# A change to a kernel

A Trainium2 kernel in raw Bass. Each change is traced through the code before it is run; then its result is given, and at the end why.

## The inputs

From the reference program:

~~~python
kernel_name = 'mk_gps_d2_gnn_r8_e9a270'
~~~

The reference program's inputs, by name, type and shape:

~~~text
x: float32 [1250, 512]
src: int32 [21250]
dst: int32 [21250]
L0_gnn_Wl1: float32 [512, 512]
L0_gnn_bl1: float32 [512]
L0_gnn_Wr1: float32 [512, 512]
L0_gnn_Wl2: float32 [512, 512]
L0_gnn_bl2: float32 [512]
L0_gnn_Wr2: float32 [512, 512]
L0_mix_Wq: float32 [512, 512]
L0_mix_Wk: float32 [512, 512]
L0_mix_Wv: float32 [512, 512]
L0_mix_W1: float32 [512, 512]
L0_mix_W2: float32 [512, 512]
L0_ffn_Wg: float32 [512, 8]
L0_ffn_bg: float32 [8]
L0_ffn_W1: float32 [8, 512, 256]
L0_ffn_b1: float32 [8, 256]
L0_ffn_W2: float32 [8, 256, 512]
L0_ffn_b2: float32 [8, 512]
L1_gnn_W1: float32 [512, 1024]
L1_gnn_b1: float32 [1024]
L1_gnn_W2: float32 [1024, 512]
L1_gnn_b2: float32 [512]
L1_mix_W_qk: float32 [1024, 512]
L1_ffn_ln_g: float32 [512]
L1_ffn_ln_b: float32 [512]
L1_ffn_Wq: float32 [512, 512]
L1_ffn_Wk: float32 [512, 512]
L1_ffn_Wv: float32 [512, 512]
L1_ffn_Wo: float32 [512, 512]
L1_ffn_qn_g: float32 [64]
L1_ffn_kn_g: float32 [64]
L1_ffn_gate_W: float32 [512, 8]
L1_ffn_gate_b: float32 [8]
L1_ffn_W1: float32 [8, 512, 256]
L1_ffn_b1: float32 [8, 256]
L1_ffn_W2: float32 [8, 256, 512]
L1_ffn_b2: float32 [8, 512]
~~~

## The kernel

This version passes the check below. Parts that the changes do not touch are left out, as marked.

~~~python
from contextlib import ExitStack
import concourse.bass as bass
from concourse import mybir
F32 = mybir.dt.float32
F32R = mybir.dt.float32r
BF16 = mybir.dt.bfloat16
F16 = mybir.dt.float16
I32 = mybir.dt.int32
ALU = mybir.AluOpType
ACT = mybir.ActivationFunctionType
AX_X = mybir.AxisListType.X
N = 1250
D = 512
TILE = 125
NT = N // TILE
FB = D // 128
# ... lines 17 to 21 left out
WIN = 128
LASTWIN = N - WIN
SETS, ST, SPAN = 34, 5, 48
LASTSPAN = N - SPAN
# ... lines 26 to 32 stand in the diff
def build(nc, x, src, dst, L0_gnn_Wl1, L0_gnn_bl1, L0_gnn_Wr1, L0_gnn_Wl2, L0_gnn_bl2, L0_gnn_Wr2,
          L0_mix_Wq, L0_mix_Wk, L0_mix_Wv, L0_mix_W1, L0_mix_W2,
          L0_ffn_Wg, L0_ffn_bg, L0_ffn_W1, L0_ffn_b1, L0_ffn_W2, L0_ffn_b2,
          L1_gnn_W1, L1_gnn_b1, L1_gnn_W2, L1_gnn_b2, L1_mix_W_qk,
# ... lines 37 to 40 left out
    with ctx:
        def at(name, shape, dt, offset):
            return nc.alloc_sbuf_tensor_at(name, shape, dt, offset=offset)
# ... lines 44 to 48 left out
        class Pair:
            def __init__(self, name, shape, offset, size=None, lo_at=None):
                size = lo_at - offset if lo_at else size or 4 * width(shape[1:])
                self.hi = at(name + "_hi", shape, F32R, offset)
                self.hi32 = AsF32(self.hi)
                self.lo = at(name + "_lo", shape, F32R, offset + size)
                self.lo32 = at(name + "_was", shape, F32, offset + size)
# ... lines 56 to 62 left out
        SLOT = 20480
        S = [A0 + 50016 + SLOT * k for k in range(6)]
# ... lines 65 to 68 left out
        ident = at("ident", [128, 128], F32, M0 + 5024)
# ... lines 70 to 78 left out
        ones2 = at("ones2", [128, 8], F32, m + 960)
        flags = at("flags", [1, 24], I32, m + 992)
        zero = at("zero", [128, 8], F32, m + 1088)
        xn = Pair("xn", [125, NT, D], S[0], SLOT)
        xnT = Pair("xnT", [128, FB, N], S[2], SLOT)
# ... lines 84 to 97 left out
        WB = Pair("WB", [128, FB, D], WB0)
# ... lines 99 to 149 left out
        X1 = at("X1", [125, NT, D], F32, S[5])
# ... lines 151 to 161 left out
        before = at("before", [125, E, E], F32, r0 + 1664)
# ... lines 163 to 166 left out
        owner = at("owner", [125, SLOTS, E - 1], F32, r0 + 2752)
# ... lines 168 to 170 left out
        xs = [at(f"xs{r}", [128, D], F32, S[3] + 9216 + 2048 * r) for r in range(NXS)]
# ... lines 172 to 176 left out
        slotM = at("slotM", [125, NT, SLOTS], F32, S[3] + 16576)
# ... lines 178 to 180 left out
        ids = at("ids", [125, NT], F32, S[3] + 20224)
        idxF = at("idxF", [128, SLOTS], F32, S[3] + 20288)
        idx = at("idx", [128, SLOTS], mybir.dt.uint32, S[3] + 20384)
        over16 = at("over16", [125, NT, SLOTS - 1], F32, S[3] + 14336)
# ... lines 185 to 198 stand in the diff
        bgB = [at(f"bgB{s}", [125, E], F32, GT_[s] + 4352) for s in range(2)]
        iota8 = at("iota8", [125, E], F32, GT_[0] + 4384)
        lgt = [at(f"lgt{s}", [125, NT, E], F32, GT_[s] + 4416) for s in range(2)]
        ex = [at(f"ex{s}", [125, NT, E], F32, GT_[s] + 4736) for s in range(2)]
        cand = at("cand", [125, NT, E], F32, GT_[0] + 5056)
        gred = [at(f"gred{s}", [125, 4, NT], F32, (S[3] + 20064, GT_[1] + 5376)[s]) for s in range(2)]
# ... lines 205 to 214 stand in the diff
        zT = Pair("zT", [128, FB, N], S[2], SLOT)
        h1T = Pair("h1T", [128, FB, N], S[1], lo_at=S[5])
        y3 = Pair("y3", [125, NT, D], S[4], lo_at=S[0])
        xg = [at(f"xg{r}", [125, D], F32, (S[1], S[1] + 2048, S[1] + 16384, S[1] + 18432)[r]) for r in range(WIDE)]
# ... lines 219 to 222 left out
        hxT = Pair("hxT", [128, FB, N], S[2], SLOT)
# ... lines 224 to 248 left out
        WT = {k: dram("WT_" + k, (D, D)) for k in torch_w}
        Xn = dram("x_rows", (N + 1, D))
        Ys = dram("y_slots", (SLOTS * 128, D))
# ... lines 252 to 255 left out
        def sem(name):
            return ctx.enter_context(nc.semaphore(name))
# ... lines 258 to 264 left out
        unit_in = [sem("unit_in0"), sem("unit_in1")]
        wr1_in = sem("wr1_in")
        unit_hi, unit_ready = sem("unit_hi"), sem("unit_ready")
        x_in = [sem(f"x_in{r}") for r in range(WIDE)]
        x_out = [sem(f"x_out{r}") for r in range(WIDE)]
        ln_var, ln_std, ln_xnf, ln_hi = sem("ln_var"), sem("ln_std"), sem("ln_xnf"), sem("ln_hi")
# ... lines 271 to 276 left out
        wt_out = [sem("wt_out0"), sem("wt_out1")]
# ... lines 278 to 281 left out
        pair_hi, pair_lo = sem("pair_hi"), sem("pair_lo")
# ... lines 283 to 294 left out
        w_hi = [sem(f"w{m + 1}_hi") for m in range(2)]
        w_ready = [sem(f"w{m + 1}_ready") for m in range(2)]
        bias_placed = sem("bias_placed")
        x2_sum, xn2_lo = sem("x2_sum"), sem("xn2_lo")
# ... lines 299 to 310 stand in the diff
        y3_hi, y3_ready = sem("y3_hi"), sem("y3_ready")
        x3_sum = sem("x3_sum")
        hx_hi, hx_ready = sem("hx_hi"), sem("hx_ready")
# ... lines 314 to 323 left out
        def plan(key, bank_):
            uses[bank_] += 1
            assert key not in place
            place[key] = (bank_, uses[bank_])
        ring_at = [0]
        def plan_ring(keys, ring=tuple(range(BANKS))):
            for key in keys:
                plan(key, ring[ring_at[0] % len(ring)])
                ring_at[0] += 1
# ... lines 333 to 363 left out
        ring_at[0] = 0
# ... lines 365 to 368 left out
        def still_made(eng, g):
            if g in BY_DVE:
                eng.wait_ge(still_by_dve, BY_DVE.index(g) + 1)
# ... lines 372 to 379 left out
        plan(("lg", 0), 7)
        ring_at[0] = 0
        for i in range(NT + 1):
            if i < NT:
                plan_ring([("a2", i)], (0, 1, 2, 3, 4, 5, 6))
            if i >= 1:
                plan_ring([("xt", 1, i - 1)], (0, 1, 2, 3, 4, 5, 6))
        ring_at[0] = 0
# ... lines 388 to 394 stand in the diff
        UNITS += [("Wqk1", 1), ("Wqk0", 0), ("gW1a", 1), ("gW2a", 0), ("gW1b", 1), ("gW2b", 0)]
        UNITS += [("aWv", 1), ("aWq", 0), ("aWk", 1)]
        WIDE_STAGES = ["xn", "xm0", "xa3", "xm1"]
        X_LOADS = ["x", "xmix", "xr2", "xq", "xa3", "xm1"]
        X_STORES = ["xmix", "xn", "xm0", "xq", "xa3", "xm1"]
        PARTS = [[i for i in range(NT) if i * WIDE // NT == r] for r in range(WIDE)]
        def plan_moe(s):
# ... lines 402 to 411 left out
            for b in range(BANKS):
                uses[b] += 4 * (PAIRS - 1)
            hd(7)
# ... lines 415 to 428 stand in the diff
            if g > 0:
                plan_ring([(k, i) for i in (2 * g - 2, 2 * g - 1) for k in ("dn", "mx")])
        plan_ring([("z", f, c) for f in range(FB) for c in range(3)])
# ... lines 432 to 434 left out
        for i in range(NT + 3):
            if i < NT:
                plan_ring([("a3", i)])
            if 2 <= i < NT + 2:
                plan_ring([("xt", 4, i - 2)])
# ... lines 440 to 497 left out
        ring_at[0] = 0
# ... lines 499 to 513 left out
        def bank(key):
            return PS[:, place[key][0], :]
        def completed(eng, key, later=0):
            b, n = place[key]
            eng.wait_ge(filled[b], later + n)
        def carried(eng, key, later=0):
            b, n = place[key]
            eng.wait_ge(drained[b], later + n)
        def drain(ins, key):
            ins.then_inc(drained[place[key][0]], 1)
        def natural(w):
            return w.rearrange("(b p) n -> p b n", p=128)
# ... lines 526 to 543 left out
        def x_stored(eng, key):
            r, n = out_no[key]
            eng.wait_ge(x_out[r], 16 * n)
        unit_no, landed = {}, [0, 0]
# ... lines 548 to 552 left out
        def unit_split(eng, name):
            eng.wait_ge(unit_ready, unit_no[name][2])
# ... lines 555 to 560 left out
        def _(sp):
# ... lines 562 to 566 left out
            sp.dma_start(rawk[:], natural(L0_mix_Wk)).then_inc(rawk_in, 16)
# ... lines 568 to 578 left out
            for i in range(2, NT):
                sp.wait_ge(ln_xnf, i - 1)
                load_x(("x", i), xin, i)
                if i == 2:
                    sp.dma_start(W1p.lo32[:], natural(L0_mix_W1)).then_inc(unit_in[0], 16)
                    sp.dma_start(raw2[:], natural(L0_mix_W2)).then_inc(raw2_in, 16)
                elif i == 3:
                    sp.dma_start(Wvp.lo32[:], natural(L0_mix_Wv)).then_inc(unit_in[1], 16)
                elif i == 4:
                    load_vectors()
                elif i == 5:
                    sp.dma_start(rawq[:], natural(L0_mix_Wq)).then_inc(rawq_in, 16)
            def load_raw(n):
                sp.dma_start(wraw[n % 2][:], natural(torch_w[names[n]])).then_inc(wraw_in[n % 2], 16)
            def store_transpose(n):
# ... lines 594 to 597 left out
                sp.dma_start(natural(WT[names[n]]), wout[n % 2][:]).then_inc(wt_out[n % 2], 16)
# ... lines 599 to 603 left out
            def load_unit(name, view):
                region = unit_no[name][0]
                sp.dma_start((WA, WB)[region].lo32[:], view).then_inc(unit_in[region], 16)
# ... lines 607 to 615 left out
            def load_transposed(name):
                n = names.index(name)
                sp.wait_ge(wt_out[n % 2], 16 * (n // 2 + 1))
                load_unit(name, natural(WT[name]))
# ... lines 620 to 622 left out
            for i in range(NT + 1):
# ... lines 624 to 632 left out
                if i >= 1:
# ... lines 634 to 640 left out
                    if i == NT - 1:
                        completed(sp, ("q", NT - 1))
                        sp.wait_ge(wt_out[1], 16)
                        sp.dma_start(WB.lo32[:], natural(WT["Wr1"])).then_inc(wr1_in, 16)
# ... lines 645 to 661 left out
            sp.dma_start(WgP[0].lo32[:], natural(L0_ffn_Wg)).then_inc(moe_in[0], 16)
# ... lines 663 to 680 left out
            for e in range(E):
                sp.dma_start(W2all[:, e, :, :], natural(L0_ffn_W2[e])).then_inc(moe_placed, 16)
            xnv = Xn[0:N, :].rearrange("(t p) d -> t p d", p=TILE)
            for i in range(NT):
                r, n = out_no[("xn", i)]
                sp.wait_ge(ln_xnf, lnno[(1, i)] + 1)
# ... lines 687 to 697 left out
            completed(sp, ("a2", NT - 1))
            for e in range(E):
                sp.dma_start(W1all[:, e, :, :], natural(L0_ffn_W1[e])).then_inc(moe_placed, 16)
# ... lines 701 to 716 stand in the diff
            for i in range(NT - WIDE, NT):
                x_stored(sp, ("xm0", i))
            for i in range(NT + 1):
                if i < NT:
                    if i >= 2:
                        x_stored(sp, ("xq", i - 2))
# ... lines 723 to 726 left out
                if i == NT - 1:
                    completed(sp, ("q2", NQ - 1, FB - 1))
                    load_unit("gW2a", natural(L1_gnn_W2[0:D, :]))
            completed(sp, ("h1", 0, FB - 1, 2))
            load_unit("gW1b", natural(L1_gnn_W1[:, D:2 * D]))
            completed(sp, ("yy", 0, NT - 1))
            load_unit("gW2b", natural(L1_gnn_W2[D:2 * D, :]))
            completed(sp, ("h1", 1, FB - 1, 2))
            load_unit("aWv", natural(L1_ffn_Wv))
# ... lines 736 to 738 left out
            stream("xa3", "xq", xev, xfv, xg, lambda i: sp.wait_ge(x3_sum, i + 1),
                   lambda i: sp.wait_ge(ln_xnf, lnno[(3, i)] + 1))
# ... lines 741 to 743 left out
            sp.dma_start(Wo.lo32[:], natural(L1_ffn_Wo)).then_inc(wo_in, 16)
# ... lines 745 to 749 left out
            sp.dma_start(WgP[1].lo32[:], natural(L1_ffn_gate_W)).then_inc(moe_in[1], 16)
# ... lines 751 to 766 left out
        def _(pool):
# ... lines 768 to 787 left out
            def split(name):
                region, landed_, _ = unit_no[name]
                pair = unit_pair(name)
                pool.wait_ge(unit_in[region], landed_)
                rounded(pair).then_inc(unit_hi, 1)
                pool.wait_ge(unit_hi, unit_no[name][2])
                pool.tensor_tensor(pair.lo[:], pair.lo32[:], pair.hi32[:], ALU.subtract).then_inc(unit_ready, 1)
# ... lines 795 to 819 left out
            def split_gate_weights(s):
                pool.wait_ge(moe_in[s], 48)
                for n, pair in enumerate((WgP[s], b2P[s])):
                    rounded(pair).then_inc(wg_hi, 1)
                    pool.wait_ge(wg_hi, n + 1)
                    pool.tensor_tensor(pair.lo[:], pair.lo32[:], pair.hi32[:], ALU.subtract).then_inc(wg_ready, 1)
            def split_experts(s):
                def part(e, e_, m):
# ... lines 828 to 832 left out
                    pool.tensor_tensor(pair.lo[:], pair.lo32[:], pair.hi32[:], ALU.subtract).then_inc(w_ready[m], 1)
# ... lines 834 to 857 left out
            for i in range(NT - WIDE, NT):
                x_stored(pool, ("xn", i))
            for n in range(SLOTS):
                if n >= NXS:
                    completed(pool, ("xA", n - NXS))
                pool.indirect_dma_start(out=xs[n % NXS][:], out_offset=None, in_=Xn[:],
                                        in_offset=bass.IndirectOffsetOnAxis(ap=idx[:, n:n + 1], axis=0))\
                    .then_inc(rows_in[n % NXS], 16)
            def x_plus_acc(s, i):
                carried(pool, ("eo", s, 6, i))
# ... lines 868 to 905 stand in the diff
                    .then_inc(xs_whole, 1)
            for name in ("gW1a", "gW2a", "gW1b", "gW2b", "aWv", "aWq", "aWk"):
                split(name)
# ... lines 909 to 980 left out
        def _(act):
            def hi(key, dst_, src_):
                completed(act, key)
                act_his.append(key)
                act.activation(dst_, src_, ACT.Copy).then_inc(hi_done, 1)
            def ln_sqrt(s, i):
                n = lnno[(s, i)]
                st = LNS[n % 2]
                act.wait_ge(ln_var, n + 1)
                act.activation(st[:, 9:10], st[:, 8:9], ACT.Sqrt).then_inc(ln_std, 1)
            def ln_T_hi(s, i, T):
                key = ("xt", s, i)
                hi(key, T.hi[:, :, i * TILE:(i + 1) * TILE],
                   bank(key)[:, 0:FB * TILE].rearrange("p (b n) -> p b n", b=FB))
            def work_hi(key):
# ... lines 996 to 998 left out
                elif key[0] == "mi":
                    b = key[1]
                    act.wait_ge(mi_sum, b + 1)
                    act.activation(MI.hi[:, b, :], MI.lo32[:, b, :], ACT.Copy).then_inc(mi_hi, 1)
# ... lines 1003 to 1005 left out
            for i in range(NT + 1):
                if i + 1 < NT:
                    ln_sqrt(0, i + 1)
                if i < NT:
                    act.wait_ge(ln_xnf, i + 1)
                    act.activation(xn.hi[:, i, :], xnf[i % 2][:], ACT.Copy).then_inc(ln_hi, 1)
# ... lines 1012 to 1015 left out
            def k_exp(b):
# ... lines 1017 to 1020 left out
                for c, (o, w) in enumerate(CH):
                    drain(act.activation(kT[b % 2][:, o:o + w], bank(("k", b, c))[:, 0:w], ACT.Exp,
# ... lines 1023 to 1026 left out
            def context_hi(b):
                carried(act, ("cx", b))
                act.activation(ctxp.hi[:, b, :], cxt[:], ACT.Copy).then_inc(cx_hi, 1)
            k_exp(0)
            for b in range(FB):
# ... lines 1032 to 1047 left out
                drain(act.activation(c1f[:], bank(("c1", b)), ACT.Copy), ("c1", b))
            c1_turned(FB - 1)
            def q_exp(i):
# ... lines 1051 to 1054 left out
                drain(act.activation(qe[i % 2][:], bank(("q", i))[0:TILE, :], ACT.Exp,
# ... lines 1056 to 1058 left out
            for i in range(NT):
                if i + 1 < NT:
                    q_exp(i + 1)
                for key in torch_after(i):
# ... lines 1063 to 1065 left out
                    if n >= 2 and ib == 0:
                        act.wait_ge(wt_out[n % 2], 16 * (n // 2))
                    drain(act.activation(wout[n % 2][:, ib, :], bank(key), ACT.Copy), key)
# ... lines 1069 to 1072 left out
            act.activation(AT[:, 0:4, :], zero[0:TILE, 0:1].broadcast_to((TILE, 4 * N))
                           .rearrange("p (j n) -> p j n", j=4), ACT.Copy).then_inc(at_zero, 1)
            act.wait_ge(wt_out[0], 16 * 3)
            act.wait_ge(wt_out[1], 16 * 3)
# ... lines 1077 to 1107 left out
            def pair_high():
                act.wait_ge(wr1_in, 16)
                act.activation(WB.hi[:], WB.lo32[:], ACT.Copy).then_inc(pair_hi, 1)
# ... lines 1111 to 1134 left out
            for f in range(FB):
                for c, (o, w) in enumerate(CH):
                    n += 1
                    act.wait_ge(a1_sum, n)
                    act.activation(hT.hi[:, f, o:o + w], hT.lo32[:, f, o:o + w], ACT.Relu).then_inc(a1_hi, 1)
# ... lines 1140 to 1153 left out
            def gate_exp(s):
                act.wait_ge(lg_less, s + 1)
                act.activation(ex[s][:], lgt[s][:], ACT.Exp).then_inc(lg_exp, 1)
            def acc_starts(s):
                for c, (o, w) in enumerate(CH):
                    hi(("gt", s, c), gT[s].hi[:, o:o + w], bank(("gt", s, c))[0:E, 0:w])
                for i in range(NT):
                    key = ("ac", s, i)
                    completed(act, key)
                    drain(act.activation(acc[:, i, :], bank(key)[0:TILE, :], ACT.Copy), key)
# ... lines 1164 to 1182 left out
            for n in range(SLOTS + 3):
                if n < SLOTS:
# ... lines 1185 to 1188 left out
                    drain(act.activation(xsT[n % 2][:], bank(key).rearrange("p (b n) -> p b n", b=FB), ACT.Copy), key)
                if 0 <= n - 2 < SLOTS:
                    m = n - 2
                    key = ("xC", m)
                    completed(act, key)
                    if m >= 2:
# ... lines 1195 to 1223 stand in the diff
            def q_exps(g, f):
                act.wait_ge(q_min, g * FB + f + 1)
                q_ = q2[g % 2].lo32[:, f, :]
                act.activation(q_, q_, ACT.Exp).then_inc(q_exped, 1)
            def q_his(g, f):
                carried(act, ("q2", g, f))
                act.activation(q2[g % 2].hi[:, f, :], q2[g % 2].lo32[:, f, :], ACT.Copy).then_inc(q_hi, 1)
            for g in range(NQ):
# ... lines 1232 to 1236 left out
                for i in (2 * g, 2 * g + 1):
                    act.wait_ge(xs_scaled, i + 1)
                    act.activation(xn2.hi[:, i, :], xn2.lo32[:, i, :], ACT.Copy).then_inc(xs_hi, 1)
            for n, (f, c) in enumerate(HX):
                o, w = CH[c]
                carried(act, ("z", f, c))
                act.activation(zT.hi[:, f, o:o + w], zT.lo32[:, f, o:o + w], ACT.Copy).then_inc(z_hi, 1)
            x_stored(act, ("xq", NT - 2))
            x_stored(act, ("xq", NT - 1))
            for hf in range(2):
                for f, c in HX:
# ... lines 1248 to 1254 left out
                    act.activation(h1T.hi[:, f, o:o + w], h1T.lo32[:, f, o:o + w], ACT.Copy).then_inc(h1_hi, 1)
                for i in range(NT):
                    key = ("yy", hf, i)
                    if hf == 0:
                        completed(act, key)
                        drain(act.activation(y3.lo32[:, i, :], bank(key)[0:TILE, :], ACT.Copy,
                                             scale=dinc[:, i:i + 1]), key)
                    else:
                        carried(act, key)
                        act.activation(y3.hi[:, i, :], y3.lo32[:, i, :], ACT.Copy).then_inc(y3_hi, 1)
            def gained(i):
# ... lines 1266 to 1274 left out
                act.activation(hxT.hi[:, :, sl], hxT.lo32[:, :, sl], ACT.Copy).then_inc(hx_hi, 1)
            def v_out(i):
                completed(act, ("pv", i))
                drain(act.activation(V32[:, i, :], bank(("pv", i))[0:TILE, :], ACT.Copy), ("pv", i))
# ... lines 1279 to 1307 left out
            for n, (s, w, i) in enumerate(UNIT_TILES):
# ... lines 1309 to 1318 left out
                act.activation(dst_[down, odd, sl], t_[down], ACT.Copy, scale=g_[down]).then_inc(hi_done, 1)
                if n + 2 < len(UNIT_TILES):
                    roots(UNIT_TILES[n + 2][0], UNIT_TILES[n + 2][2])
                if w == "k":
                    act.wait_ge(hi_done, len(act_his))
                    act.activation(KA[down, even, sl], KA32[up, even, sl], ACT.Copy)
                    act.activation(KA[up, odd, sl], KA32[down, odd, sl], ACT.Copy).then_inc(k_twice, 1)
# ... lines 1326 to 1331 left out
            def sums(n):
# ... lines 1333 to 1339 left out
                act.activation(SUM[down, 0:w], bank(("ov", b, c, 1))[up, 0:w], ACT.Copy).then_inc(sums_out, 1)
            def out_hi(n):
# ... lines 1342 to 1345 left out
                act.activation(OT[:, b, 0, o:o + w], OT32[:, b, 1, o:o + w], ACT.Copy).then_inc(ot_hi, 1)
            def tops(n):
# ... lines 1348 to 1355 left out
                drain(act.activation(QX[n % 2][0:1, 1, 0:w], bank(key)[32:33, 0:w], ACT.Copy), key)
            tops(0)
            for g, (b, c, a, j) in enumerate(STEPS):
# ... lines 1359 to 1363 left out
                drain(act.activation(P[g % NP][:, off:w], bank(key)[0:TILE, off:w], ACT.Exp), key)
# ... lines 1365 to 1377 left out
        def _(dve):
            steps = [0]
            def blk(t, w=TILE):
                return slice(t * w, (t + 1) * w)
# ... lines 1382 to 1385 left out
            def lo(key, dst_, src_, hi_):
                dve_los.append(key)
                dve.wait_ge(hi_done, len(dve_los))
                drain(dve.tensor_tensor(dst_, src_, hi_, ALU.subtract), key)
            def ln_stats(s, i, x_):
                n = lnno[(s, i)]
                st = LNS[n % 2]
                if n >= 2:
                    dve.wait_ge(ln_xnf, n - 1)
# ... lines 1395 to 1397 left out
            def ln_norm(s, i, x_, xnf_):
                n = lnno[(s, i)]
                st = LNS[n % 2]
                dve.wait_ge(ln_std, n + 1)
                link(dve.reciprocal(st[:, 10:11], st[:, 9:10]))
                dve.tensor_scalar(xnf_, x_, st[:, 6:7], st[:, 10:11], ALU.subtract, ALU.mult).then_inc(ln_xnf, 1)
# ... lines 1404 to 1407 left out
            def work_lo(key):
# ... lines 1409 to 1415 left out
                elif key[0] == "mi":
# ... lines 1417 to 1421 left out
                    dve.tensor_tensor(MI.lo32[:, b, sl], MI.lo32[:, b, sl], ident[:], ALU.add).then_inc(mi_sum, 1)
# ... lines 1423 to 1429 left out
            for i in range(NT + 1):
# ... lines 1431 to 1433 left out
                if i < NT:
# ... lines 1435 to 1438 left out
                    dve.wait_ge(ln_hi, i + 1)
# ... lines 1440 to 1454 left out
            def context(b):
# ... lines 1456 to 1462 left out
                dve.tensor_tensor(ctxp.lo[:, b, :], cxt[:], ctxp.hi32[:, b, :], ALU.subtract).then_inc(cx_ready, 1)
# ... lines 1464 to 1668 left out
            def a2_x(i):
# ... lines 1670 to 1673 left out
                drain(dve.scalar_tensor_tensor(out=X1[:, i, :], in0=bank(("a2", i))[0:TILE, :],
# ... lines 1675 to 1685 left out
            def logits_less_max(s):
# ... lines 1687 to 1701 left out
                dve.tensor_tensor(lgt[s][:], lgt[s][:], over(gred[s][:, 0, :]), ALU.subtract).then_inc(lg_less, 1)
# ... lines 1703 to 1714 left out
            def hidden_parts(s, e, e_, later):
                h = hE[e % 2]
                for n, (f, c) in enumerate([(f, c) for f in range(2) for c in range(3)]):
                    o, w = CH[c]
                    carried(dve, ("hd", s, e, f, c), later)
                    dve.tensor_copy(h.hi[:, f, o:o + w], h.lo32[:, f, o:o + w]).then_inc(hid_hi, 1)
                    dve.wait_ge(hid_hi, e_ * 6 + (n + 1))
                    dve.tensor_tensor(h.lo[:, f, o:o + w], h.lo32[:, f, o:o + w], h.hi32[:, f, o:o + w],
                                      ALU.subtract).then_inc(hid_ready, 1)
# ... lines 1724 to 1752 left out
            dve.tensor_tensor(hot[:], cand[:], over(gred[0][:, 3, :]), ALU.is_equal).then_inc(routed, 1)
# ... lines 1754 to 1795 left out
            drain(dve.tensor_scalar(idxF[:], bank(key)[:, 0:SLOTS], float(N), None, ALU.add), key)
# ... lines 1797 to 1811 left out
            for n in range(SLOTS + 3):
# ... lines 1813 to 1821 left out
                if 0 <= n - 3 < SLOTS:
                    m = n - 3
                    e = dve.value_load(slotE[0:1, m:m + 1], min_val=0, max_val=E - 1)
                    key = ("xD", m)
                    completed(dve, key)
                    if m >= NXS:
                        dve.wait_ge(ys_out[m % NXS], 16 * (m // NXS))
                    drain(dve.tensor_tensor(ysl[m % NXS][:], bank(key),
                                            B2all[:, bass.ds(e, 1), :].rearrange("p a n -> p (a n)"), ALU.add), key)
            def last_added(s, i):
                key = ("eo", s, 7, i)
                dve.wait_ge(x2_sum, i + 1)
                completed(dve, key)
# ... lines 1835 to 1881 stand in the diff
            def q_mins(g, f):
                completed(dve, ("q2", g, f))
                dve.tensor_scalar(q2[g % 2].lo32[:, f, :], bank(("q2", g, f))[:, 0:QC], 0.0, None, ALU.min)\
# ... lines 1885 to 1890 left out
            def q_los(g, f):
                q_ = q2[g % 2]
                dve.wait_ge(q_hi, g * FB + f + 1)
                dve.tensor_tensor(q_.lo[:, f, :], q_.lo32[:, f, :], q_.hi32[:, f, :], ALU.subtract).then_inc(q_ready, 1)
# ... lines 1895 to 1928 left out
            for n, (f, c) in enumerate(HX):
# ... lines 1930 to 1935 left out
                dve.tensor_tensor(zT.lo[:, f, o:o + w], z_, zT.hi32[:, f, o:o + w], ALU.subtract).then_inc(z_ready, 1)
            for hf in range(2):
                for n, (f, c) in enumerate(HX):
                    o, w = CH[c]
                    dve.wait_ge(h1_hi, hf * len(HX) + n + 1)
                    dve.tensor_tensor(h1T.lo[:, f, o:o + w], h1T.lo32[:, f, o:o + w], h1T.hi32[:, f, o:o + w],
                                      ALU.subtract).then_inc(h1_ready, 1)
                if hf == 0:
                    continue
                for i in range(NT):
# ... lines 1946 to 1952 left out
                    dve.tensor_tensor(y3.lo[:, i, :], y_, y3.hi32[:, i, :], ALU.subtract).then_inc(y3_ready, 1)
# ... lines 1954 to 1959 left out
            for i in range(NT + 1):
# ... lines 1961 to 1974 left out
                if i < NT:
                    ln_norm(3, i, xg[i % WIDE][:], xnA[i % 2][:])
                    dve.wait_ge(ln_xnf, lnno[(3, i)] + 1)
# ... lines 1978 to 2073 left out
            def out_lo(n):
# ... lines 2075 to 2077 left out
                dve.tensor_tensor(OT[:, b, 1, o:o + w], OT32[:, b, 1, o:o + w], OT[:, b, 0, o:o + w].bitcast(F32),
                                  ALU.subtract).then_inc(ot_ready, 1)
# ... lines 2080 to 2104 left out
            dve.tensor_tensor(gate[:], ex[1][:], over(gred[1][:, 2, :]), ALU.mult).then_inc(gate_ready, 1)
# ... lines 2106 to 2109 left out
        def _(pe):
# ... lines 2111 to 2114 left out
            def opened(key, later=0):
                b, n = place[key]
                if n > 1:
                    pe.wait_ge(drained[b], later + (n - 1))
                return PS[:, b, :]
            def done(ins, key):
                ins.then_inc(filled[place[key][0]], 1)
# ... lines 2122 to 2124 left out
            def blk(b, w=128):
                return slice(b * w, (b + 1) * w)
# ... lines 2127 to 2130 left out
            def ln_T(s, i, xnf_):
                pe.wait_ge(ln_xnf, lnno[(s, i)] + 1)
                o = opened(("xt", s, i))
                for b in range(FB):
                    ins = pe.transpose(o[:, blk(b, TILE)], xnf_[:, blk(b)], ident[0:TILE, 0:TILE])
                done(ins, ("xt", s, i))
# ... lines 2137 to 2276 left out
            def beside(key):
                if key == ("y1", 0):
                    unit_split(pe, "Wl1")
                if key == ("r1", 0, 0):
                    pe.wait_ge(pair_lo, 1)
# ... lines 2282 to 2457 left out
            def slot_turned(n):
                pe.wait_ge(rows_in[n % NXS], 16 * (n // NXS + 1))
# ... lines 2460 to 2463 left out
            def slot_hidden(n):
# ... lines 2465 to 2471 left out
                done(ins, ("xB", n))
            def slot_hidden_turned(n):
                carried(pe, ("xB", n))
                o = opened(("xC", n))
                for f in range(2):
                    ins = pe.transpose(o[:, blk(f)], hid[n % 2][:, blk(f)], ident[:])
                done(ins, ("xC", n))
            def slot_out(n):
                e = pe.value_load(slotE[0:1, n:n + 1], min_val=0, max_val=E - 1)
                carried(pe, ("xC", n))
                o = opened(("xD", n))
# ... lines 2483 to 2485 left out
                                    start=(f == 0), stop=(f == 1))
                done(ins, ("xD", n))
            for n in range(SLOTS + 3):
# ... lines 2489 to 2508 stand in the diff
                    if i == NT - 1:
# ... lines 2510 to 2524 stand in the diff
                    if g == 1:
                        carried(pe, ("kv", FB - 1))
                        carried(pe, ("ks",))
                    pe.wait_ge(q_ready, g * FB)
                    q_ = q2[(g - 1) % 2]
                    for t in range(2):
                        i = 2 * g - 2 + t
                        product(("dn", i), opened(("dn", i))[0:TILE, 0:2],
                                [(of(q_, al, b, blk(t, TILE)), of(ksum, al, b, al)) for b in range(FB)])
# ... lines 2534 to 2538 left out
            def _(fast_):
                for f, c in HX:
                    counts_moving(("z", f, c), xn2, f, c, fast_)
# ... lines 2542 to 2691 left out
~~~

## The check

Each version is built for the chip and then run in the instruction-level simulator with its race detector on. The run must end, and the outputs must be finite and agree with the reference within bounds. A version can fail by a data race, a semaphore race, a deadlock, NaN or inf, wrong values, a read of memory that it has not written, or a refusal by the build. The simulator fills memory that was never written with NaN and refuses most reads of bytes that still belong to an earlier tile.

## Change 1, to the kernel above

~~~diff
--- before.py
+++ after.py
@@ -26,7 +26,6 @@
 NMOVE, NSTILL, BEHIND = 8, 4, 2
 SLOTS = 17
 NXS = 3
-NYG = 6
 EPS = 1e-5
 BANKS = 8
 WIDE = 4
@@ -185,14 +184,14 @@
         xnS = at("xnS", [125, NT, D], F32, S[4])
         xsT = [at(f"xsT{r}", [128, FB, 128], F32, S[4] + 2048 * r) for r in range(2)]
         ysl = [at(f"ysl{r}", [128, D], F32, S[4] + 4096 + 2048 * r) for r in range(NXS)]
-        yg = [at(f"yg{r}", [125, D], F32, S[1] + 2048 * r + 4096 * (r // 4)) for r in range(NYG)]
+        yg = [at(f"yg{r}", [125, D], F32, S[1] + 2048 * r) for r in range(NXS)]
+        rawq1 = at("rawq1", [128, FB, D], F32, S[4] + 10240)
         zeros = at("zeros", [128, D], F32, S[4] + 14336)
         acc = at("acc", [125, NT, D], F32, S[0])
         hE = [Pair(f"hE{r}", [128, 2, N], S[4 + r], 10016) for r in range(2)]
         W1P = [Pair(f"mW1{r}", [128, FB, HID], (WA0, WB0)[r]) for r in range(2)]
         W2P = [Pair(f"mW2{r}", [128, 2, D], (WA0, WB0)[r] + 8192) for r in range(2)]
         X3 = at("X3", [125, NT, D], F32, S[1])
-        xnm = [at(f"xnm{r}", [125, D], F32, S[1] + 8192 + 2048 * r) for r in range(2)]
         GT_ = [S[3], A0 + 40000]
         WgP = [Pair(f"WgP{s}", [128, FB, E], GT_[s], 128) for s in range(2)]
         b2P = [Pair(f"b2P{s}", [E, 1, D], GT_[s] + 256) for s in range(2)]
@@ -205,10 +204,11 @@
         gT = [Pair(f"gT{s}", [E, N], (S[5], A0)[s], 5024) for s in range(2)]
         xn2 = Pair("xn2", [125, NT, D], S[4], lo_at=S[0])
         QC = 2 * TILE
-        kx = [at(f"kx{r}", [125, D], F32, S[1] + 2048 * r) for r in range(3)]
-        kacc = at("kacc", [125, D], F32, S[1] + 6144)
-        kp = [Pair(f"kp{r}", [125, D], S[1] + 8192 + 4096 * r) for r in range(2)]
-        ksum = Pair("ksum", [128, FB, 2], S[1] + 16384)
+        kx = [at(f"kx{r}", [125, D], F32, S[1] + 6144 + 2048 * r) for r in range(2)]
+        kp = [Pair(f"kp{r}", [125, D], S[1] + 10240 + 4096 * r) for r in range(2)]
+        ksrow = at("ksrow", [2, D], F32, S[1] + 18432)
+        onesK = at("onesK", [125, 64], F32R, S[2] + 20032)
+        ksum = Pair("ksum", [128, FB, 2], S[3] + 20288)
         kv = Pair("kv", [128, FB, D], S[5])
         xq = [at(f"xq{r}", [125, D], F32, S[5] + 16384 + 2048 * r) for r in range(2)]
         q2 = [Pair(f"q2_{r}", [128, FB, QC], S[1] + 8064 * r, 4032) for r in range(2)]
@@ -299,12 +299,11 @@
         moe_placed, routed = sem("moe_placed"), sem("routed")
         lg_tiles = sem("lg_tiles")
         rows_in = [sem(f"rows_in{r}") for r in range(NXS)]
-        taken_in = [sem(f"taken_in{r}") for r in range(NXS)]
         ys_out = [sem(f"ys_out{r}") for r in range(NXS)]
         x2_done = sem("x2_done")
         k_min, k_exped, k_hi, k_ready, k_used = (sem(n) for n in ("k_min", "k_exped", "k_hi", "k_ready", "k_used"))
         q_min, q_exped, q_hi, q_ready = (sem(n) for n in ("q_min", "q_exped", "q_hi", "q_ready"))
-        kacc_done, self_loops = sem("kacc_done"), sem("self_loops")
+        ones_k, self_loops = sem("ones_k"), sem("self_loops")
         xs_whole, xs_scaled, xs_hi, xs_ready = (sem(n) for n in ("xs_whole", "xs_scaled", "xs_hi", "xs_ready"))
         z_hi, z_ready = sem("z_hi"), sem("z_ready")
         h1_hi, h1_ready = sem("h1_hi"), sem("h1_ready")
@@ -388,7 +387,7 @@
         plan_ring([("rk",), ("iv",)])
         for n in range(SLOTS + 3):
             plan_ring([(k, n - back) for back, k in enumerate(("xA", "xB", "xC", "xD")) if 0 <= n - back < SLOTS])
-        plan_ring([("xt", 2, i) for i in range(NT)])
+        plan_ring([("xt", 2, i) for i in range(NT)], (0,))
         lnno = {(s, i): NT * s + i for s in range(3) for i in range(NT)}
         lnno |= {(3 + s, i): 3 * NT + 2 * i + s for s in range(2) for i in range(NT)}
         UNITS = [("W1", 0), ("Wv", 1), ("Wl1", 0), ("Wl2", 0), ("Wr2", 1)]
@@ -415,14 +414,15 @@
             eo(6)
             eo(7)
         PAIRS = E // 2 - 1
-        LOW = (0, 1, 2, 3)
         for b in range(FB):
             plan(("kv", b), 4 + b)
-        plan_ring([("k2", i) for i in range(NT)], LOW)
+        ring_at[0] = 0
+        plan_ring([("k2", i) for i in range(NT)], (1, 2))
+        plan(("ka",), 3)
         plan(("ks",), 3)
         ring_at[0] = 0
         NQ = N // QC
-        QKAT = 5
+        SPLITQ = 5
         for g in range(NQ + 1):
             if g < NQ:
                 plan_ring([("q2", g, f) for f in range(FB)])
@@ -701,16 +701,19 @@
             sp.dma_start(B1all[:].rearrange("p e n -> p (e n)"), over_parts(L0_ffn_b1, E * HID)).then_inc(moe_placed, 16)
             carried(sp, ("a2", NT - 1))
             sp.dma_start(B2all[:].rearrange("p e n -> p (e n)"), over_parts(L0_ffn_b2, E * D)).then_inc(moe_placed, 16)
+            for i in range(NT - WIDE, NT):
+                x_stored(sp, ("xn", i))
+            sp.wait_ge(wt_out[names.index("Wqk1") % 2], 16 * (names.index("Wqk1") // 2 + 1))
+            sp.dma_start(rawq1[:], natural(WT["Wqk1"])).then_inc(unit_in[1], 16)
             for n in range(SLOTS):
                 carried(sp, ("xD", n))
                 sp.dma_start(Ys[128 * n:128 * (n + 1), :], ysl[n % NXS][:]).then_inc(ys_out[n % NXS], 16)
-            load_transposed("Wqk1")
+            load_transposed("Wqk0")
             xdv = xd.rearrange("(t p) d -> t p d", p=TILE)
             for i in range(NT):
                 r, n = out_no[("xm0", i)]
                 sp.wait_ge(x2_done, i + 1)
                 sp.dma_start(xdv[i], X1[:, i, :]).then_inc(x_out[r], 16)
-            load_transposed("Wqk0")
             completed(sp, ("k2", NT - 1))
             load_unit("gW1a", natural(L1_gnn_W1[:, 0:D]))
             xev, xfv = (a.rearrange("(t p) d -> t p d", p=TILE) for a in (xe, xf))
@@ -868,38 +871,29 @@
                 x_landed(pool, ("xm1", i))
                 pool.tensor_tensor(X3[:, i, :], X3[:, i, :], acc[:, i, :], ALU.add).then_inc(x2_sum, 1)
             def row_taken(t):
-                if t % NYG < NXS:
-                    return rows_in[t % NYG], 16 * (len(range(t % NYG, SLOTS, NXS)) + t // NYG + 1)
-                return taken_in[t % NYG - NXS], 16 * (t // NYG + 1)
+                return rows_in[t % NXS], 16 * (len(range(t % NXS, SLOTS, NXS)) + t // NXS + 1)
             def gather(t):
-                if t >= NYG:
-                    pool.wait_ge(x2_done, t - NYG + 1)
-                pool.indirect_dma_start(out=yg[t % NYG][:], out_offset=None, in_=Ys[:],
+                if t >= NXS:
+                    pool.wait_ge(x2_done, t - NXS + 1)
+                pool.indirect_dma_start(out=yg[t % NXS][:], out_offset=None, in_=Ys[:],
                                         in_offset=bass.IndirectOffsetOnAxis(ap=pos[:, t:t + 1], axis=0))\
                     .then_inc(row_taken(t)[0], 16)
             for r in range(NXS):
                 pool.wait_ge(ys_out[r], 16 * len(range(r, SLOTS, NXS)))
             completed(pool, ("xD", SLOTS - 1))
             carried(pool, ("xD", SLOTS - 1))
-            for t in range(NYG):
+            for t in range(NXS):
                 gather(t)
+            pool.memset(onesK[:].bitcast(F32), 1.0).then_inc(ones_k, 1)
             for i in range(NT):
+                completed(pool, ("xt", 2, i))
                 pool.wait_ge(ln_hi, NT + i + 1)
-                pool.tensor_tensor(xn2.lo[:, i, :], xnm[i % 2][:], xn2.hi32[:, i, :], ALU.subtract)\
+                pool.tensor_tensor(xn2.lo[:, i, :], xn2.lo32[:, i, :], xn2.hi32[:, i, :], ALU.subtract)\
                     .then_inc(xn2_lo, 1)
-                if i + NYG < NT:
-                    gather(i + NYG)
-            pool.wait_ge(xn2_lo, NT)
-            completed(pool, ("xt", 2, NT - 1))
-            for i in range(NT - WIDE, NT):
-                x_stored(pool, ("xm0", i))
-            pool.memset(kacc[:], 0.0).then_inc(kacc_done, 1)
-            for i in range(NT):
-                if i == 1:
+                if i + NXS < NT:
+                    gather(i + NXS)
+                if i == SPLITQ:
                     split("Wqk0")
-                carried(pool, ("k2", i))
-                pool.wait_ge(kacc_done, i + 1)
-                pool.tensor_tensor(kacc[:], kacc[:], kx[i % 3][:], ALU.add).then_inc(kacc_done, 1)
             completed(pool, ("kv", FB - 1))
             for i in range(NT):
                 pool.tensor_tensor(xn2.lo32[:, i, :], xn2.hi32[:, i, :], xn2.lo[:, i, :].bitcast(F32), ALU.add)\
@@ -1195,29 +1189,31 @@
                         completed(act, ("xD", m - 2))
                     drain(act.activation(hidT[m % 2][:], bank(key)[:, 0:HID].rearrange("p (f n) -> p f n", f=2),
                                          ACT.Relu), key)
-            def qk_high(b):
-                if b == 0:
-                    act.wait_ge(unit_in[1], unit_no["Wqk1"][1])
-                act.activation(WB.hi[:, b, :], WB.lo32[:, b, :], ACT.Copy).then_inc(pair_hi, 1)
-            ln_sqrt(2, 0)
-            for i in range(NT + 1):
-                if i >= 1:
-                    ln_T_hi(2, i - 1, xnT)
-                if i < NT:
-                    act.wait_ge(ln_xnf, lnno[(2, i)] + 1)
-                    act.activation(xn2.hi[:, i, :], xnm[i % 2][:], ACT.Copy).then_inc(ln_hi, 1)
-                if i + 1 < NT:
-                    ln_sqrt(2, i + 1)
-                if 0 <= i - QKAT < FB:
-                    qk_high(i - QKAT)
-            act.wait_ge(xn2_lo, NT)
-            for i in range(NT):
-                act.wait_ge(k_min, i + 1)
-                act.activation(kx[i % 3][:], kx[i % 3][:], ACT.Exp).then_inc(k_exped, 1)
+            act.wait_ge(unit_in[1], unit_no["Wqk1"][1])
+            completed(act, ("xD", SLOTS - 1))
+            for b in range(FB):
+                act.activation(WB.hi[:, b, :], rawq1[:, b, :], ACT.Copy).then_inc(pair_hi, 1)
+            def k_high(i):
                 carried(act, ("k2", i))
                 if i >= 2:
                     act.wait_ge(k_used, i - 1)
-                act.activation(kp[i % 2].hi[:], kx[i % 3][:], ACT.Copy).then_inc(k_hi, 1)
+                act.activation(kp[i % 2].hi[:], kx[i % 2][:], ACT.Copy).then_inc(k_hi, 1)
+            ln_sqrt(2, 0)
+            for i in range(NT + 4):
+                if 0 <= i - 3 < NT:
+                    k_high(i - 3)
+                if 0 <= i - 1 < NT:
+                    ln_T_hi(2, i - 1, xnT)
+                if 0 <= i - 2 < NT:
+                    act.wait_ge(k_min, i - 1)
+                    act.activation(kx[i % 2][:], kx[i % 2][:], ACT.Exp).then_inc(k_exped, 1)
+                if i < NT:
+                    act.wait_ge(ln_xnf, lnno[(2, i)] + 1)
+                    act.activation(xn2.hi[:, i, :], xn2.lo32[:, i, :], ACT.Copy).then_inc(ln_hi, 1)
+                if i + 1 < NT:
+                    ln_sqrt(2, i + 1)
+            for i in range(NT - WIDE, NT):
+                x_stored(act, ("xm0", i))
             for b in range(FB):
                 hi(("kv", b), kv.hi[:, b, :], bank(("kv", b)))
             hi(("ks",), ksum.hi[:], bank(("ks",))[:, 0:2 * FB].rearrange("p (b a) -> p b a", b=FB))
@@ -1835,47 +1831,43 @@
                 drain(dve.scalar_tensor_tensor(out=X3[:, i, :], in0=bank(key)[0:TILE, :], scalar=gate[:, i, 7:8],
                                                in1=X3[:, i, :], op0=ALU.mult, op1=ALU.add), key)
             def row_landed(t):
-                if t % NYG < NXS:
-                    dve.wait_ge(rows_in[t % NYG], 16 * (len(range(t % NYG, SLOTS, NXS)) + t // NYG + 1))
-                else:
-                    dve.wait_ge(taken_in[t % NYG - NXS], 16 * (t // NYG + 1))
+                dve.wait_ge(rows_in[t % NXS], 16 * (len(range(t % NXS, SLOTS, NXS)) + t // NXS + 1))
             def x2_(i):
                 row_landed(i)
-                dve.scalar_tensor_tensor(out=X1[:, i, :], in0=yg[i % NYG][:], scalar=gred[0][:, 2, i:i + 1],
+                dve.scalar_tensor_tensor(out=X1[:, i, :], in0=yg[i % NXS][:], scalar=gred[0][:, 2, i:i + 1],
                                          in1=X1[:, i, :], op0=ALU.mult, op1=ALU.add).then_inc(x2_done, 1)
                 dve.wait_ge(x2_done, i + 1)
                 ln_stats(2, i, X1[:, i, :])
-            def qk_low(b):
+            for b in range(FB):
                 dve.wait_ge(pair_hi, b + 2)
-                dve.tensor_tensor(WB.lo[:, b, :], WB.lo32[:, b, :], WB.hi32[:, b, :], ALU.subtract).then_inc(pair_lo, 1)
+                dve.tensor_tensor(WB.lo[:, b, :], rawq1[:, b, :], WB.hi32[:, b, :], ALU.subtract).then_inc(pair_lo, 1)
+            def k_below(i):
+                completed(dve, ("k2", i))
+                dve.tensor_scalar(kx[i % 2][:], bank(("k2", i))[0:TILE, :], 0.0, None, ALU.min).then_inc(k_min, 1)
+            def k_above(i):
+                dve.wait_ge(k_exped, i + 1)
+                drain(dve.scalar_tensor_tensor(out=kx[i % 2][:], in0=bank(("k2", i))[0:TILE, :], scalar=0.0,
+                                               in1=kx[i % 2][:], op0=ALU.max, op1=ALU.add), ("k2", i))
+            def k_low(i):
+                dve.wait_ge(k_hi, i + 1)
+                dve.tensor_tensor(kp[i % 2].lo[:], kx[i % 2][:], kp[i % 2].hi32[:], ALU.subtract).then_inc(k_ready, 1)
             x2_(0)
-            for i in range(NT + 1):
+            for i in range(NT + 4):
+                if 0 <= i - 2 < NT:
+                    k_below(i - 2)
+                if 0 <= i - 3 < NT:
+                    k_low(i - 3)
                 if i < NT:
-                    if i >= 2:
-                        completed(dve, ("xt", 2, i - 2))
-                        dve.wait_ge(xn2_lo, i - 1)
-                    ln_norm(2, i, X1[:, i, :], xnm[i % 2][:])
-                    if i + 1 < NT:
-                        x2_(i + 1)
-                if i >= 1:
+                    ln_norm(2, i, X1[:, i, :], xn2.lo32[:, i, :])
+                if i + 1 < NT:
+                    x2_(i + 1)
+                if 0 <= i - 1 < NT:
                     ln_T_lo(2, i - 1, xnT)
-                if 0 <= i - QKAT < FB:
-                    qk_low(i - QKAT)
-            for i in range(NT - WIDE, NT):
-                x_stored(dve, ("xm0", i))
-            for i in range(NT):
-                key = ("k2", i)
-                ps = bank(key)[0:TILE, :]
-                completed(dve, key)
-                if i >= 3:
-                    dve.wait_ge(kacc_done, i - 1)
-                    dve.wait_ge(k_ready, i - 2)
-                dve.tensor_scalar(kx[i % 3][:], ps, 0.0, None, ALU.min).then_inc(k_min, 1)
-                dve.wait_ge(k_exped, i + 1)
-                drain(dve.scalar_tensor_tensor(out=kx[i % 3][:], in0=ps, scalar=0.0, in1=kx[i % 3][:],
-                                               op0=ALU.max, op1=ALU.add), key)
-                dve.wait_ge(k_hi, i + 1)
-                dve.tensor_tensor(kp[i % 2].lo[:], kx[i % 3][:], kp[i % 2].hi32[:], ALU.subtract).then_inc(k_ready, 1)
+                if 0 <= i - 2 < NT:
+                    k_above(i - 2)
+            key = ("ka",)
+            completed(dve, key)
+            drain(dve.tensor_copy(ksrow[:], bank(key)[0:2, :]), key)
             for b in range(FB):
                 lo(("kv", b), kv.lo[:, b, :], bank(("kv", b)), kv.hi32[:, b, :])
             lo(("ks",), ksum.lo[:], bank(("ks",))[:, 0:2 * FB].rearrange("p (b a) -> p b a", b=FB), ksum.hi32[:])
@@ -2489,20 +2481,18 @@
                 for back, part in enumerate((slot_turned, slot_hidden, slot_hidden_turned, slot_out)):
                     if 0 <= n - back < SLOTS:
                         part(n - back)
-            for i in range(NT):
-                ln_T(2, i, xnm[i % 2])
             def k2_tile(i):
+                carried(pe, ("xt", 2, i))
                 product(("k2", i), opened(("k2", i))[0:TILE, :],
                         [(of(xnT, al, kb, blk(i, TILE)), of(WB, al, kb, al)) for kb in range(FB)])
-            for i in range(NT):
-                carried(pe, ("xt", 2, i))
-            pe.wait_ge(pair_lo, FB + 1)
-            k2_tile(0)
-            pe.wait_ge(xn2_lo, NT)
-            for i in range(NT):
-                if i + 1 < NT:
-                    k2_tile(i + 1)
+            def kv_tile(i):
+                pe.wait_ge(xn2_lo, i + 1)
                 pe.wait_ge(k_ready, i + 1)
+                o = opened(("ka",)) if i == 0 else bank(("ka",))
+                pe.matmul(o[0:64, :], onesK[:], kp[i % 2].hi[:], start=(i == 0), stop=False)
+                ins = pe.matmul(o[0:64, :], onesK[:], kp[i % 2].lo[:], start=False, stop=(i == NT - 1))
+                if i == NT - 1:
+                    done(ins, ("ka",))
                 for b in range(FB):
                     o = opened(("kv", b)) if i == 0 else bank(("kv", b))
                     ins = mm3(o, of(kp[i % 2], al, blk(b)), of(xn2, al, i, al), i == 0, i == NT - 1)
@@ -2510,15 +2500,28 @@
                         done(ins, ("kv", b))
                 if i < NT - 1:
                     ins.then_inc(k_used, 1)
-            pe.wait_ge(kacc_done, NT + 1)
-            o = opened(("ks",))
-            for b in range(FB):
-                ins = pe.matmul(o[:, 2 * b:2 * b + 2], kacc[:, blk(b)], ones2[0:TILE, 0:2], start=True, stop=True)
-            done(ins, ("ks",))
+            def ks_turned():
+                carried(pe, ("ka",))
+                o = opened(("ks",))
+                for b in range(FB):
+                    ins = pe.transpose(o[:, 2 * b:2 * b + 2], ksrow[0:2, blk(b)], ident[0:2, 0:2])
+                done(ins, ("ks",))
+            pe.wait_ge(ones_k, 1)
+            for i in range(NT + 3):
+                if i < NT:
+                    ln_T(2, i, xn2.lo32[:, i, :])
+                if i == 1:
+                    pe.wait_ge(pair_lo, FB + 1)
+                if 0 <= i - 1 < NT:
+                    k2_tile(i - 1)
+                if 0 <= i - 3 < NT:
+                    kv_tile(i - 3)
             unit_split(pe, "Wqk0")
             for g in range(NQ + 1):
                 if g < NQ:
                     for f in range(FB):
+                        if (g, f) == (0, 3):
+                            ks_turned()
                         product(("q2", g, f), opened(("q2", g, f))[:, 0:QC],
                                 [(of(WA, al, kb, blk(f)), of(xnT, al, kb, blk(g, QC))) for kb in range(FB)])
                 if g > 0:
~~~

### Trace

1. Hunks in diff order.
- `NYG` is removed.
- SBUF: `yg` has three buffers at S[1]. `rawq1` is new at S[4]+10240. `xnm` is gone. `kx`, `kp`, `ksrow`, `onesK` and `ksum` are placed anew, and `kacc` is gone.
- Semaphores: `taken_in` and `kacc_done` go, `ones_k` arrives.
- PSUM: `xt 2` moves to bank 0, `k2` to banks 1 and 2, `ka` then `ks` to bank 3.
- SP: an early load of Wqk1 into `rawq1`. The Wqk0 load comes before the xm0 stores.
- Pool: three-deep gathers, in-place `xn2.lo`, Wqk0 split at tile 5.
- ACT, DVE, PE: norm, transpose, k2 and kv work merge into one skewed loop. The K sum becomes a ones matmul plus transposes.

2. Space in S[1]: `yg` 0..6144, `kx` 6144..10240, `kp` 10240..18432 (two pairs of 4096), `ksrow` 18432..20480. These are disjoint and end exactly at the slot. `onesK` is 256 bytes at S[2]+20032..20288, past `xnT.hi`, which ends at 20000. `ksum` takes 64 bytes at S[3]+20288..20352, past `xnT.lo` (20000) and `gred[0]` (20224). It covers `idxF`, whose use ended with the routing. `zT.lo` also ends at 20000, so `ksum` survives until `dn`.

3. `rawq1` covers S[4]+10240..18432. `ysl` ends at 10240. It lies over `xnS` tiles 5..8 and over `zeros` (14336..16384). Are the old readers finished when the DMA writes? SP waits `x_stored(sp, ("xn", i))` for the last four tiles, which covers the stores. Any PE reader of `xnS` tile 8, and the writer and reader of `zeros`, are in left-out lines. The printed lines show no collision and no closing line either, so this stays a residual risk.

4. `rawq1` data: SP waits `wt_out` for Wqk1's store, so the DRAM rows have landed. ACT waits `unit_in[1]`, then `completed(act, ("xD", SLOTS - 1))`, then writes `WB.hi`. PE weight reads are over by then. DVE may still read `B2all` for xD 16. Its address is left out. Its load waits for `carried(a2)` rather than only PE completion, which does not place it in WB. DVE waits `pair_hi` at 2..5 and writes `WB.lo`; PE waits `pair_lo` at 5. The counts match the one earlier increment of each.

5. `xn2.hi` later overwrites `rawq1` on ACT. ACT's own reads come earlier, and DVE's `WB.lo` subtractions precede its `x2_(0)`. ACT waits `ln_xnf` from after that. Completion of the DVE reads is covered by that later DVE completion on a strict FIFO engine. `xn2.hi` over `ysl` is ordered through Pool's `ys_out` waits, the gather and `row_landed`.

6. Gathers: `rows_in[r]` has 6, 6, 5 slot increments of 16. Row 0 waits for 112, row 3 for 128, row 9 for 160, row 2 for 96. Gather 3 waits `x2_done` 1, so row 0 has landed and been read, and two DMAs never share a semaphore in flight.

7. In-place norm: DVE writes `xn2.lo32[i]`. PE transposes it and ACT copies it. Pool waits `completed(xt 2 i)` and `ln_hi` NT+i+1 before overwriting. PE waits `xn2_lo` i+1 before kv. Removing Pool's own `xn2_lo` wait leaves the later add without one, but `completed(pool, ("kv", FB - 1))` implies PE saw all ten.

8. Deadlock by hand.
- Trip 0: DVE norm 0, ACT hi 0 and sqrt 1 after `x2_(1)`, PE turn 0.
- Trip 1: ACT `ln_T_hi(0)`, DVE norm 1, then `ln_T_lo(0)`, then PE k2 0.
- Trip 2: DVE `k_below(0)`, ACT exp 0, DVE `k_above(0)`.
- Trip 3: ACT `k_high(0)` before its `ln_T_hi(2)`, DVE `k_low(0)`, PE kv 0.
- Trip 5: ACT `k_high(2)` needs `k_used` 1 from PE trip 3, which needs DVE's trip-3 `k_low` and Pool's `xn2_lo` 1. All of these are behind.
- Pool's split at tile 5 needs SP's Wqk0 load, issued before any `x2_done` wait.
- Trip 12: `k_high(9)`, `k_low(9)`, kv 9. `k_used` reaches 9, and `k_high(9)` needs 8.
No cycle appears.

9. `kx` with two buffers: `k_below(j)` overwrites tile j-2. `k_low(j-2)` ran one trip earlier and had waited for ACT's `k_hi`. Does anything still read it? The Pool accumulator reader is gone. `kp.lo` is protected because `k_hi` follows `k_used` on ACT.

10. PSUM: bank 0 is reopened only after `ln_T_lo` drains it. k2 i waits for k2 i-2's drain. In bank 3, `ka` accumulates alone, with start only at i=0. `ks` waits `carried(ka)`, and q2 (0,3), the next planned user of bank 3, follows `ks_turned()`. DVE drains `ka` before waiting on kv or ks highs, so PE can proceed. The highs and lows keep the same order: kv 0..3, ks.

11. Sum value: hi and lo are each multiplied by exact ones. Rows 0 and 1 of `ka` hold the same sum. A [2,128] transpose with a 2×2 identity gives [128,2], the duplicated columns `ksum` had before. `onesK` is written by Pool through an F32 view into SBUF, and PE waits `ones_k`. The Trainium skill does not say anything against a 1.0 stored so; 64 output partitions in one 2 KiB bank are legal.

12. S[5]: `kv.hi` overwrites X1. ACT now waits for the xm0 stores, and DVE's `kv.lo` follows `hi_done`. The `xq` load follows SP's own waits and `completed(k2, NT-1)`, which implies DVE finished every norm. Later `q2` writes over `kp` follow kv completion.

13. Weighing: every count and cross-engine order that is printed closes. The riskiest new access is the early DMA into `rawq1`; the `x_stored(xn)` waits close its store hazard, while `zeros` and transpose readers stay unseen. A data race there would be the likeliest failure. The forecast is a pass.

Verdict before the run: it passes the check (chance of passing: 70 in 100).

### Result

The version failed with a data race.

~~~text
RaceCondition: Single-core race (core 0)
WRITE(rawq1_226) without proper synchronization with prior op READ(xnS_217) which is PE instruction #2269, but this WRITE is only synchronized with PE instructions through #2268. The current op is SDMA packets on HWDGE queue of SP (qSPDynamicHW) engines 0,1,2,3,4,5,6,7,8,9,10,11,12,13,14,15 (#100 on engine 0).
Prior Instruction I-12195 :  PE Matmult wait:S[drained4]>=27 out=[dt.float32@PS_set+2048:[[4096, 128], [1, 125]]] in=[dt.float32@ident_50_set:[[128, 125], [1, 125]], dt.float32@xnS_217_set+4096:[[5120, 125], [1, 128]]] start_tensor_calc=True stop_tensor_calc=True is_transpose=True tile_size=(128, 128) tile_position=(0, 0) 
Current Instruction I-542 :  SP DMACopy wait:S[wt_out1]>=48 out=[dt.float32@rawq1_226_set:[[2048, 128], [512, 4], [1, 512]]] in=[dt.float32@WT_Wqk1_set:[[512, 128], [65536, 4], [1, 512]]] queue=qSPDynamicHW mode=Copy oob_is_err=True cce_op=AluOpType.bypass single_packet=False ant_dge_precooked=True  update:S[unit_in1]+=16
~~~

## Trying a fix

Step 3 left this open: PE #2269 transposes `xnS` at element 4096, tile 8, into bank 4, while SP's `rawq1` DMA knows PE only through #2268. SP needs `completed` for `("xA", 0)`: it follows those transposes and, likely, the end of `zeros`' use too.

~~~diff
--- before.py
+++ after.py
@@ -704,4 +704,5 @@
             for i in range(NT - WIDE, NT):
                 x_stored(sp, ("xn", i))
+            completed(sp, ("xA", 0))
             sp.wait_ge(wt_out[names.index("Wqk1") % 2], 16 * (names.index("Wqk1") // 2 + 1))
             sp.dma_start(rawq1[:], natural(WT["Wqk1"])).then_inc(unit_in[1], 16)
~~~

PE issues `xA` 0 after every layer-norm transpose of `xnS`, so its completion orders tiles 5 to 8 before the DMA. SP next waited for `xD` 0 anyway, which needs `xA` 0, so no cycle is added and no count changes. The left-out users of `zeros` may still race if they do not precede the first gather, and the merged loop has not yet run. A pass is more likely than not. Chance of passing: 70 in 100.

The patched version passed the check.

The run confirms that the wait closes the reported race; the patched version was not run on a chip. The patch cures the fault but adds more order than needed: completion of tile 8's transpose would do for the reported read, while `xA` 0 also waits for the first gathered rows. It gives up the load's overlap with that part. That `xA` 0 follows the transposes in PE's code, and what `zeros` needs, were guesses at left-out lines.

## Why change 1 failed

The bytes of an older tensor that another engine accessed may be overwritten only after a wait that implies the completion of each such access to them; the message names a reader with no such wait; the Trainium skill's big-picture page calls unsynchronised access to one memory a real hazard. Before the change Wqk1 was loaded after the loop of `carried(sp, ("xD", n))`, and no `rawq1` lay over `xnS`. A chip could transpose weight bytes as activations; no run shows how often.

The trace in hindsight. Step 3 went wrong. It found the overlap with `xnS` tiles 5..8 and even named tile 8's PE reader, then set it down as "a residual risk" without listing what SP's waits imply.

The printed lines gave good grounds to doubt the order, though the call that transposes `xnS` and some of SP's lines are left out. `sp.wait_ge(ln_xnf, lnno[(1, i)] + 1)` gates each `xn` store on DVE. The body of `ln_T` starts with `pe.wait_ge(ln_xnf, lnno[(s, i)] + 1)`, so store and transpose both hang on the norm, side by side. The plan loop places `("xt", 1, 8)` after `("a2", 9)`, so, if PE issues them in that order, `carried(sp, ("a2", NT - 1))` does not imply it. The message agrees: it puts the transpose in bank 4, as the plan does, just past the last PE instruction that SP knows of.

Step 13 repeated the gap: it said that every printed order closes, although no printed wait of SP covers tile 8's transpose, named the race as the likeliest failure, and still forecast a pass. The doubt about `zeros` is not settled: the patched version keeps its placement, but its later wait may order that buffer's users as well.

To carry over. When a write, such as a DMA load, is moved earlier into a buffer laid over an older tensor, list every earlier reader and writer of the overlapped bytes and match each to a wait that implies its completion. A finished store of the same tile says nothing about a PE transpose that starts from the same producer.
